# A change to a kernel

A Trainium2 kernel in Tile for eight cores. Each change is traced through the code before it is run; then its result is given, and at the end why.

## The inputs

From the reference program:

~~~python
kernel_name = 'mk_xattn_seq_d1_seqx_r8_1d617c'
~~~

The reference program's inputs, by name, type and shape, before any split over the cores:

~~~text
x: bfloat16 [64, 64, 256]
ctx_2048: bfloat16 [64, 64, 256]
L0_xattn_ln1_w: bfloat16 [256]
L0_xattn_ln1_b: bfloat16 [256]
L0_xattn_ln2_w: bfloat16 [256]
L0_xattn_ln2_b: bfloat16 [256]
L0_xattn_maa_x: bfloat16 [256]
L0_xattn_maa_w1: bfloat16 [256, 160]
L0_xattn_maa_w2: bfloat16 [5, 32, 256]
L0_xattn_maa_stack: bfloat16 [5, 256]
L0_xattn_time_decay: bfloat16 [256]
L0_xattn_decay_w1: bfloat16 [256, 64]
L0_xattn_decay_w2: bfloat16 [64, 256]
L0_xattn_faaaa: bfloat16 [32, 8]
L0_xattn_Wr: bfloat16 [256, 256]
L0_xattn_Wk: bfloat16 [256, 256]
L0_xattn_Wv: bfloat16 [256, 256]
L0_xattn_Wg: bfloat16 [256, 256]
L0_xattn_Wo: bfloat16 [256, 256]
L0_xattn_gn_w: bfloat16 [256]
L0_xattn_gn_b: bfloat16 [256]
L0_xattn_ffn_maa_k: bfloat16 [256]
L0_xattn_ffn_maa_r: bfloat16 [256]
L0_xattn_ffn_Wk: bfloat16 [256, 256]
L0_xattn_ffn_Wr: bfloat16 [256, 256]
L0_xattn_ffn_Wv: bfloat16 [256, 256]
~~~

## The kernel

This version passes the check below. Parts that the changes do not touch are left out, as marked.

~~~python
import heapq
from contextlib import ExitStack
import einops
import numpy as np
import ml_dtypes
from concourse import mybir
from concourse.kernels.custom_comms.operand import get_peer_info
from concourse.libnrt import PhysicalAddress
A = mybir.ActivationFunctionType
O = mybir.AluOpType
BF = mybir.dt.bfloat16
F32 = mybir.dt.float32
# ... lines 13 to 18 left out
def _consts():
    p = np.arange(128)
    same = (p[:, None] // 8 == p[None, :] % 16).astype(np.float32)
    ident = np.eye(128, dtype=np.float32)
    cen = same * ((p[:, None] % 8 == p[None, :] // 16) - 0.125)
    l2 = np.zeros((128, 2, 2, 16), np.float32)
    sd = np.zeros((128, 2, 128), np.float32)
    vc = np.zeros((128, 2, 32), np.float32)
    sel = np.zeros((128, 2, 128), np.float32)
    for e in range(2):
        l2[:, e, e, :] = p[:, None] // 8 == np.arange(16)[None, :]
# ... lines 30 to 34 left out
    mask = np.zeros((128, 4, 64), np.float32)
    for i in range(4):
        mask[32 * i : 32 * i + 32, i, :] = 1.0
    return ident, np.concatenate([a.reshape(128, -1) for a in (same, cen, l2, sd, vc, sel, mask)], axis=1)
class View:
# ... lines 40 to 44 left out
    def rearrange(self, pat, **kw):
        return View(self.tile, self.part, einops.rearrange(self.ids, pat, **kw), self.chain + [("rearrange", (pat,), kw)])
    def to_broadcast(self, shape):
        ids = np.broadcast_to(self.ids, [1] + list(shape[1:]))
        return View(self.tile, self.part, ids, self.chain + [("to_broadcast", (shape,), {})])
    def bitcast(self, dt):
        return View(self.tile, self.part, self.ids, self.chain + [("bitcast", (dt,), {})])
    def real(self):
        ap = self.tile.real()
        for f, a, kw in self.chain:
            ap = getattr(ap, f)(*a, **kw)
        return ap
    @property
    def cols(self):
        return self.ids.size
    @property
    def shape(self):
        return (len(self.part),) + self.ids.shape[1:]
class Logical:
    def __init__(self, pool, shape, dt, name, psum):
        self.pool, self.shape, self.dt, self.name, self.psum = pool, shape, dt, name, psum
        self.handle = None
        self.log = []
        self.free = int(np.prod(shape[1:]))
        self.users = 0
    def real(self):
        if self.handle is None:
            if self.psum:
                self.handle = self.pool.tile(self.shape, self.dt, name=self.name, tag="ps")
            else:
                self.handle = self.pool.tile(self.shape, self.dt, name=self.name)
        return self.handle
    def __getitem__(self, k):
        ids = np.arange(self.free).reshape([1] + list(self.shape[1:]))
        return View(self, range(self.shape[0]), ids, [])[k]
class Group:
    def __init__(self):
# ... lines 82 to 90 stand in the diff
    def add(self, eng, cost, emit, writes, reads, group=None, dma=0.0):
        op = Op()
# ... lines 93 to 98 stand in the diff
                t = v.tile
                p0, p1 = v.part[0], v.part[-1] + 1
                mask = np.zeros(t.free, bool)
                mask[v.ids.ravel()] = True
                for o, w, q0, q1, m in t.log:
                    if o is op:
                        continue
                    if t.psum and not w and not write and o.eng != eng:
                        op.pred.add(o)
                    elif (w or write) and q0 < p1 and p0 < q1 and (m & mask).any():
                        if group is not None and o.group is group:
                            continue
                        op.pred.add(o)
                t.log.append((op, write, p0, p1, mask))
                if t.psum and t not in op.ps_in:
                    op.ps_in.append(t)
                    t.users += 1
        if group is not None:
            group.size += 1
        self.ops.append(op)
        return op
    def schedule(self, banks=8):
        for op in self.ops:
# ... lines 122 to 130 stand in the diff
        fills = []
        free = {e: 0.0 for e in ("PE", "ACT", "DVE", "POOL", "SP")}
        ready = {e: [] for e in free}
        times = [0.0]
# ... lines 135 to 141 stand in the diff
        last = -1.0
        while times:
            t = heapq.heappop(times)
            assert t < 300.0, "schedule is stuck"
            if t <= last + 1e-9:
                continue
            last = t
            again = True
            while again:
                again = False
                for e in free:
                    if free[e] > t + 1e-9:
                        continue
                    nb = sum(b <= t + 1e-9 for b in bank_free)
                    best = None
                    for op in ready[e]:
                        if op.ready > t + 1e-9:
                            continue
                        if sum(x not in users for x in op.ps_in) > nb:
                            continue
                        if best is None or key(op) < key(best):
                            best = op
                    if best is None:
                        if e == "PE" and fill.left < 0 and len(order) < len(self.ops):
# ... lines 166 to 172 stand in the diff
                        continue
# ... lines 174 to 185 stand in the diff
                    for x in op.ps_in:
                        if x not in users:
                            users[x] = [x.users, bank_free.index(min(bank_free)), 0.0]
                            bank_free[users[x][1]] = 1e9
                        u = users[x]
                        u[0] -= 1
                        u[2] = max(u[2], done)
                        if not u[0]:
                            bank_free[u[1]] = u[2]
                            heapq.heappush(times, u[2])
                    for s in op.succ:
                        s.left -= 1
                        s.ready = max(s.ready, end if e == "PE" and s.eng == "PE" else done)
                        if not s.left:
                            ready[s.eng].append(s)
                    heapq.heappush(times, done)
                    order.append(op)
                    if op is fill:
                        op.left = -1
                    again = True
# ... lines 206 to 212 stand in the diff
        with self.tc.manual_schedule(engines={E.PE, E.DVE, E.Activation, E.Pool, E.SP}):
            for op in order:
                if op.group is not None:
                    g = op.group
                    g.done += 1
                    op.emit(g.done == 1, g.done == g.size)
                else:
                    op.emit()
class Rec:
    def __init__(self, prog, name, eng):
        self.prog, self.name, self.eng = prog, name, eng
    def cost(self, f, out, ins, kw):
        n = out.cols
        vs = [out] + ins
        ps = any(v.tile.psum for v in vs)
        wide = any(v.tile.dt != BF for v in vs if v.cols > 1)
        ptr = sum(v.cols == 1 for v in ins) if n > 1 else 0
        if f == "dma_start":
            return 0.5 if self.name == "POOL" else 0.4
# ... lines 232 to 245 stand in the diff
            return 0.335
# ... lines 247 to 253 stand in the diff
            grp = kw.pop("group", None)
            views = [a for a in list(args) + list(kw.values()) if isinstance(a, View)]
            fn = getattr(self.eng, f)
            R = lambda a: a.real() if isinstance(a, View) else a
            pw = {"pw": O.pow in args}
            if f == "dma_start":
                outs_ = [views[0]] if isinstance(args[0], View) else []
                c, nb = self.cost(f, views[0], [], {}), views[0].cols * len(views[0].part) * 2 / 330e3
                return self.prog.add(self.name, c, lambda: fn(*[R(a) for a in args]), outs_, views[len(outs_) :], dma=nb)
            c = self.cost(f, views[0], views[1:], pw)
            if grp is not None:
                em = lambda start, stop: fn(*[R(a) for a in args], start=start, stop=stop, skip_group_check=True)
# ... lines 266 to 274 stand in the diff
    V, G, S, T = Rec(prog, "DVE", nc.vector), Rec(prog, "POOL", nc.gpsimd), Rec(prog, "ACT", nc.scalar), Rec(prog, "PE", nc.tensor)
    SY = Rec(prog, "SP", nc.sync)
    on = lambda name: V if ON[name] in "DV" else G
    w = {k[len(PRE):]: v for k, v in ins.items() if k.startswith(PRE)}
    ident_np, cst_np = _consts()
    NCST = cst_np.shape[1]
    ident_d = nc.inline_tensor(ident_np.astype(ml_dtypes.bfloat16), name="ident_c")
    cst_d = nc.inline_tensor(cst_np.astype(ml_dtypes.bfloat16), name="cst_c")
    with ExitStack() as es:
        sb = es.enter_context(tc.sbuf_pool(name="sb", bufs=1))
        ps = es.enter_context(tc.psum_pool(name="ps", bufs=8))
        count = [0]
        class Pool_:
            def tile(self, shape, dt, name):
                count[0] += 1
                return Logical(sb, shape, dt, "%s_%d" % (name, count[0]), False)
        cp = hp = Pool_()
        def psum(name, shape, dt=F32):
            return Logical(ps, shape, dt, name, True)
        def mm(g, out, lhsT, rhs):
            T.matmul(out, lhsT, rhs, group=g)
        def tiles(g, quads):
            outs_, reads = [q[0] for q in quads], [a for q in quads for a in q[1:]]
            cost = 0.012 + 0.00051 * quads[0][2].cols
            def go(start, stop):
                for o, l, r in quads:
                    nc.tensor.matmul(o.real(), l.real(), r.real(), start=start, stop=stop, skip_group_check=True)
            if g is None:
                prog.add("PE", cost, lambda: go(True, True), outs_, reads)
            else:
                prog.add("PE", cost, go, outs_, reads, group=g)
        def tr(out, in_, idn):
            T.transpose(out, in_, idn)
        xf = ins["x"][:, :, :].flatten_outer_dims()
        X0 = cp.tile([128, 4, 256], BF, name="X0")
        SY.dma_start(X0[:], xf.rearrange("(p i) e -> p i e", i=4))
        ident = cp.tile([128, 128], BF, name="ident")
        SY.dma_start(ident[:], ident_d[:, :])
        vecs = ["ln1_w", "ln1_b", "maa_x", "time_decay"], ["faaaa", "gn_w", "gn_b", "ln2_w", "ln2_b", "ffn_maa_k", "ffn_maa_r"]
        VR = [cp.tile([2 * len(v), 128], BF, name="VR%d" % n) for n, v in enumerate(vecs)]
        def load_vec(eng, name):
            g = 0 if name in vecs[0] else 1
            n = vecs[g].index(name)
            src = w[name][:] if name != "faaaa" else w[name][:, :].rearrange("h s -> (h s)")
            eng.dma_start(VR[g][2 * n : 2 * n + 2, :], src.rearrange("(c p) -> c p", c=2))
        for name in vecs[0]:
            load_vec(SY, name)
        ctx = ins["ctx_2048"]
        S0R = cp.tile([8, 2560], BF, name="S0R")
        G.dma_start(S0R[:], ctx[:, 0:10, :].rearrange("b s e -> b (s e)"))
        w1n = cp.tile([128, 2, 160], BF, name="w1n")
        SY.dma_start(w1n[:], w["maa_w1"][:, :].rearrange("(c p) f -> p c f", c=2))
        W2r = cp.tile([96, 256], BF, name="W2r")
        SY.dma_start(W2r[:], w["maa_w2"][0:3].rearrange("n f e -> (n f) e"))
        W2s = cp.tile([64, 256], BF, name="W2s")
        SY.dma_start(W2s[:], w["maa_w2"][3:5].rearrange("n f e -> (n f) e"))
        WN = {}
        def load_w(name):
            WN[name] = cp.tile([128, 2, 256], BF, name=name + "n")
            SY.dma_start(WN[name][:], w[name][:, :].rearrange("(c p) f -> p c f", c=2))
        dw1 = cp.tile([128, 2, 64], BF, name="dw1")
        SY.dma_start(dw1[:], w["decay_w1"][:, :].rearrange("(c p) f -> p c f", c=2))
        dw2 = cp.tile([64, 256], BF, name="dw2")
        SY.dma_start(dw2[:], w["decay_w2"][:, :])
        for name in ["Wk", "Wv", "Wr", "Wg"]:
            load_w(name)
        for name in vecs[1]:
            load_vec(G, name)
        cst = cp.tile([128, NCST], BF, name="cst")
        SY.dma_start(cst[:], cst_d[:, :])
        for name in ["Wo", "ffn_Wk", "ffn_Wr", "ffn_Wv"]:
            load_w(name)
        xt = cp.tile([128, 4, 256], BF, name="xt")
        SY.dma_start(xt[:], xf.rearrange("(Q p) e -> p Q e", p=128))
        BO = cst[:, 0:128]
        CENP = cst[:, 128:256]
        L2 = lambda dd: cst[:, 256 + 32 * dd : 288 + 32 * dd]
        SD = lambda i, dd: cst[32 * i : 32 * i + 32, 320 + 128 * dd : 448 + 128 * dd]
        VC = lambda c: cst[:, 576 + 32 * c : 608 + 32 * c]
        SEL = lambda c: cst[:, 640 + 128 * c : 768 + 128 * c]
        MASK = cst[:, 896:1152].rearrange("p (i q) -> p i q", i=4)
        bcol = cp.tile([128, 2], F32, name="bcol")
        V.memset(bcol[:], 0.0)
        V.memset(bcol[96:97, 0:1], 20.0)
        V.memset(bcol[64:65, 1:2], 20.0)
        warm = cp.tile([128, 1], F32, name="warm")
        S.activation(warm[:], bcol[:, 0:1], A.Tanh)
        nhalf = cp.tile([128, 1], F32, name="nhalf")
        G.memset(nhalf[:], -0.5)
        w1a = cp.tile([128, 2, 162], BF, name="w1a")
        w1b = cp.tile([128, 2, 162], BF, name="w1b")
        for ww in (w1a, w1b):
            V.memset(ww[:, :, 96:97], 0.0)
            V.memset(ww[:, :, 161:162], 0.0)
        W2 = cp.tile([97, 5, 256], BF, name="W2")
        V.memset(W2[:], 0.0)
        zero = cp.tile([128, 128], BF, name="zero")
        V.memset(zero[:], 0.0)
        Wx = [hp.tile([128, 2, 512], F32, name="Wx") for _ in range(2)]
        for h in range(2):
            V.memset(Wx[h][:].rearrange("p c (n m) -> p (c n) m", m=16)[:, :, 0:1], 0.0)
        vt_ = []
        VRp = cp.tile([14, 128], BF, name="VRp")
        G.tensor_copy(VRp[:].rearrange("n (d h) -> n h d", d=8), VR[1][:].rearrange("n (h d) -> n h d", d=8))
        for g, rows in enumerate((VR[0], VR[1], VRp)):
            n = rows.shape[0]
            pv = psum("pv", [128, n], BF)
            T.transpose(pv[:], rows[:], ident[0:n, 0:n])
            vec = cp.tile([128, n], F32, name="vec%d" % g)
            S.activation(vec[:], pv[:], A.Copy)
            vt_.append(vec)
        def vc_(name, c, n=1):
            g = 0 if name in vecs[0] else 1
            k = 2 * vecs[g].index(name) + c
            return vt_[2 if name in ("gn_w", "gn_b") else g][:, k : k + n]
        ex = cp.tile([128, 10], F32, name="ex")
        for n, name in enumerate(["maa_x", "ffn_maa_k", "ffn_maa_r"]):
            S.activation(ex[:, 2 * n : 2 * n + 2], vc_(name, 0, 2), A.Copy, bias=1.0, scale=-1.0)
        S.activation(ex[:, 6:10], vc_("gn_w", 0, 4), A.Copy, scale=0.5)
        pst = psum("pst", [128, 2, 2, 8], BF)
        for sx_ in range(2):
            for c in range(2):
                T.transpose(pst[:, c, sx_, :], S0R[:, 256 * sx_ + 128 * c : 256 * sx_ + 128 * c + 128], ident[0:8, 0:8])
        stE = cp.tile([128, 2, 2, 8], BF, name="stE")
        S.activation(stE[:], pst[:], A.Copy)
        for c in range(2):
            for ww, sc in ((w1a, ex[:, c : c + 1]), (w1b, vc_("maa_x", c))):
                S.activation(ww[:, c, 0:96], w1n[:, c, 0:96], A.Copy, scale=sc)
                S.activation(ww[:, c, 97:161], w1n[:, c, 96:160], A.Copy, scale=sc)
        for n in range(5):
            r0 = 32 * (n % 3)
            (V if n < 3 else G).tensor_copy(W2[r0 : r0 + 32, n, :], (W2r if n < 3 else W2s)[r0 : r0 + 32, :])
        G.dma_start(W2[96:97, 0:3, :], w["maa_stack"][0:3, :].rearrange("(o n) e -> o n e", o=1))
        G.dma_start(W2[64:65, 3:5, :], w["maa_stack"][3:5, :].rearrange("(o n) e -> o n e", o=1))
        pz = psum("dummy", [128, 128], BF)
        T.transpose(pz[:], zero[:], zero[:])
        prog.filler = prog.ops[-1]
        def wtrans(name):
# ... lines 413 to 419 stand in the diff
            p = wtrans(name)
            WT[name] = cp.tile([128, 2, 256], BF, name=name + "T")
            if perm:
                S.activation(WT[name][:].rearrange("p e (c d h) -> p (e c) h d", c=2, d=8), p[:].rearrange("p e (c h d) -> p (e c) h d", c=2, d=8), A.Copy)
            else:
                S.activation(WT[name][:], p[:], A.Copy)
        def prep_v():
            p = psum("pw", [128, 2, 256])
            for ec in range(2):
                for oc in range(2):
                    T.matmul(p[:, ec, 128 * oc : 128 * oc + 128], WN["Wv"][:, oc, 128 * ec : 128 * ec + 128], CENP, start=True, stop=True)
            WT["Wv"] = cp.tile([128, 2, 256], BF, name="WvT")
            S.activation(WT["Wv"][:], p[:], A.Copy)
        def prep_scaled(name, pairs):
            p = wtrans(name)
            for key, sc in pairs:
                WT[key] = cp.tile([128, 2, 256], BF, name=key + "T")
                for c in range(2):
                    S.activation(WT[key][:, c, :], p[:, c, :], A.Copy, scale=sc(c))
        st = [dict() for _ in range(2)]
        def rsqrt(var, n, tag, scale=None, dst=None):
            vv = hp.tile([128, n], F32, name="vv" + tag)
            y = hp.tile([128, n], F32, name="y" + tag)
            t = hp.tile([128, n], F32, name="t" + tag)
            V.tensor_scalar(vv[:], var, EPS, None, O.add)
            V.tensor_scalar(y[:].bitcast(I32), vv[:].bitcast(I32), -0.5, float(0x5F3759DF), O.mult, O.add)
            for it in range(2):
                V.tensor_tensor(t[:], y[:], y[:], O.mult)
                V.scalar_tensor_tensor(t[:], t[:], -0.5, vv[:], O.mult, O.mult)
                V.scalar_tensor_tensor(y[:] if it == 0 or dst is None else dst, t[:], 1.5, y[:], O.add, O.mult)
            return y
        def shift_in(h, XB, sidx):
            z = XB[:].rearrange("p c i (b m) -> p c i b m", b=4)
            V.tensor_copy(z[:, :, 0, :, 1:16], z[:, :, 4, :, 0:15])
            G.tensor_copy(z[:, :, 0, :, 0], stE[:, :, sidx, 4 * h : 4 * h + 4])
        def s_ln1():
            bs = cp.tile([128, 4, 6], F32, name="bs1")
            mv = cp.tile([128, 4, 2], F32, name="mv1")
# ... lines 458 to 462 left out
            xh = cp.tile([128, 4, 256], BF, name="xh1")
            p = psum("ptr", [128, 2, 4, 128], BF)
            for j in range(4):
                V.tensor_scalar(xh[:, j, :], X0[:, j, :], mv[:, j, 0:1], rs[:, j : j + 1], O.subtract, O.mult)
                for c in range(2):
                    T.transpose(p[:, c, j, :], xh[:, j, 128 * c : 128 * c + 128], ident[:])
            for h in range(2):
                st[h]["XB"] = hp.tile([128, 2, 5, 64], BF, name="XB1")
            for h in range(2):
                XB = st[h]["XB"]
                for c in range(2):
                    S.activation(XB[:, c, 1:5, :], p[:, c, :, 64 * h : 64 * h + 64], A.Identity, bias=vc_("ln1_b", c), scale=vc_("ln1_w", c))
# ... lines 475 to 479 left out
        def s_w1(h):
# ... lines 481 to 483 left out
            for g, (lo, n) in enumerate(((0, 97), (97, 65))):
# ... lines 485 to 491 left out
                S.activation(t[:], pt[:], A.Tanh, bias=bcol[0:n, g : g + 1])
                d["t"].append(t)
        def s_mix(h, n):
# ... lines 495 to 503 left out
            if ON[key] == "D":
# ... lines 505 to 509 left out
            if n == 4:
                x4 = hp.tile([128, 2, 4, 64], BF, name="x4")
                on("x4").tensor_tensor(x4[:], m[:].rearrange("p c (i q) -> p c i q", i=4), d["XB"][:, :, 1:5, :], O.add)
                m = x4[:].rearrange("p c i q -> p c (i q)")
            d["m%d" % n] = m
        def proj(h, n, name):
# ... lines 516 to 518 left out
            for src in ("x", "m")[n == 4 :]:
                for oc in range(2):
                    for ec in range(2):
                        rhs = XN(h, ec) if src == "x" else d["m%d" % n][:, ec, :]
                        mm(g, p[:, oc, :], WT[name][:, ec, 128 * oc : 128 * oc + 128], rhs)
            return p
        def s_decay(h):
# ... lines 526 to 530 left out
            for c in range(2):
                mm(g, p1[:], dw1[:, c, :], d["m1"][:, c, :])
# ... lines 533 to 538 left out
            E = hp.tile([128, 2, 10, 64], BF, name="E")
            for c in range(2):
                S.activation(E[:, c, 0:10:3, :], p2[:, c, :].rearrange("p (i q) -> p i q", i=4), A.Exp, bias=vc_("time_decay", c))
            V.tensor_tensor(E[:, :, 1:5:3, :], E[:, :, 0:4:3, :], E[:, :, 3:7:3, :], O.add)
            V.tensor_tensor(E[:, :, 8, :], E[:, :, 6, :], E[:, :, 9, :], O.add)
            V.tensor_tensor(E[:, :, 5, :], E[:, :, 1, :], E[:, :, 8, :], O.add)
            V.tensor_tensor(E[:, :, 2:8:5, :], E[:, :, 1:5:3, :], E[:, :, 6:10:3, :], O.add)
            D = hp.tile([128, 2, 12, 64], BF, name="D")
            V.memset(D[:, :, 0:12:11, :], 1.0)
            S.activation(D[:, :, 8:11, :], E[:, :, 7:10, :], A.Exp, scale=-1.0)
            S.activation(D[:, :, 1:8, :], E[:, :, 0:7, :], A.Exp, scale=-1.0)
            for c in range(2):
                src = E[:, c, 5:6, :].rearrange("p o (b m) -> p o b m", b=4)[:, :, :, 0:15].to_broadcast([128, 8, 4, 15])
                dst = Wx[h][:, c, :].rearrange("p (d b m) -> p d b m", d=8, b=4)[:, :, :, 1:16]
                S.activation(dst, src, A.Exp, scale=-1.0)
            d["D"] = D
# ... lines 555 to 569 left out
        def s_g(h):
            d = st[h]
            p = proj(h, 4, "Wg")
            th = hp.tile([128, 2, 256], BF, name="th")
            S.activation(th[:], p[:], A.Tanh, scale=0.5)
# ... lines 575 to 577 left out
            on("th").tensor_scalar(th[:], th[:], 1.0, 1.0, O.add, O.mult)
            iq = lambda z: z.rearrange("p c (i q) -> p c i q", i=4)
            on("g").tensor_tensor(d["g"][:].rearrange("p c (q i) -> p c i q", i=4), iq(th[:]), iq(zg[:]), O.mult)
        def s_kp(h):
            d = st[h]
            D, k, r = d["D"], d["k"], d["r"]
            KP = hp.tile([128, 2, 4, 64], BF, name="KP")
            V.tensor_tensor(KP[:], k[:], D[:, :, 8:12, :], O.mult)
            RP = hp.tile([128, 2, 4, 64], BF, name="RP")
            V.tensor_tensor(RP[:], r[:], D[:, :, 0:4, :], O.mult)
            d["KP"], d["RP"] = KP, RP
        def s_intra(h):
            d = st[h]
            D, k, r, v = d["D"], d["k"], d["r"], d["v"]
            QD = hp.tile([128, 2, 4, 64], BF, name="QD")
            on("QD").tensor_tensor(QD[:], r[:], k[:], O.mult)
            QS = hp.tile([128, 2, 3, 64], BF, name="QS")
            on("QS").tensor_tensor(QS[:], r[:, :, 1:4, :], k[:, :, 0:3, :], O.mult)
            kd = hp.tile([128, 2, 3, 64], BF, name="kd")
            on("kd").tensor_tensor(kd[:, :, 0:2, :], k[:, :, 0:2, :], D[:, :, 4:8:3, :], O.mult)
            on("kd").tensor_tensor(kd[:, :, 2, :], k[:, :, 0, :], D[:, :, 5, :], O.mult)
            Q2 = hp.tile([128, 2, 3, 64], BF, name="Q2")
            on("Q2").tensor_tensor(Q2[:, :, 0:2, :], r[:, :, 2:4, :], kd[:, :, 0:2, :], O.mult)
            on("Q2").tensor_tensor(Q2[:, :, 2, :], r[:, :, 3, :], kd[:, :, 2, :], O.mult)
            TD = hp.tile([128, 2, 4, 64], BF, name="TD")
            TS = hp.tile([128, 2, 3, 64], BF, name="TS")
            T2 = hp.tile([128, 2, 3, 64], BF, name="T2")
            pb = psum("pb", [128, 2, 4, 64])
            g = Group()
            for c in range(2):
                mm(g, pb[:, c].rearrange("p i q -> p (i q)"), UB[c], QD[:, c].rearrange("p i q -> p (i q)"))
            ed_ = hp.tile([128, 2, 4, 64], BF, name="ed")
            if ON["TD"] == "D":
                V.tensor_tensor(TD[:], pb[:], v[:], O.mult)
            else:
                S.activation(ed_[:], pb[:], A.Copy)
                on("TD").tensor_tensor(TD[:], ed_[:], v[:], O.mult)
            pb = psum("pb", [128, 2, 3, 64])
            g = Group()
            for c in range(2):
                mm(g, pb[:, c].rearrange("p i q -> p (i q)"), BO, QS[:, c].rearrange("p i q -> p (i q)"))
            es_ = hp.tile([128, 2, 3, 64], BF, name="es")
            if ON["TS"] == "D":
                V.tensor_tensor(TS[:], pb[:], v[:, :, 0:3, :], O.mult)
            else:
                S.activation(es_[:], pb[:], A.Copy)
                on("TS").tensor_tensor(TS[:], es_[:], v[:, :, 0:3, :], O.mult)
            pb = psum("pb", [128, 2, 3, 64])
            g = Group()
            for c in range(2):
                mm(g, pb[:, c].rearrange("p i q -> p (i q)"), BO, Q2[:, c].rearrange("p i q -> p (i q)"))
            e2_ = hp.tile([128, 2, 3, 64], BF, name="e2")
            if ON["T2"] == "D":
# ... lines 631 to 633 left out
            on("T2").tensor_tensor(T2[:, :, 0:2, :], e2_[:, :, 0:2, :], v[:, :, 0:2, :], O.mult)
            on("T2").tensor_tensor(T2[:, :, 2, :], e2_[:, :, 2, :], v[:, :, 0, :], O.mult)
            d["TD"], d["TS"], d["T2"] = TD, TS, T2
        def s_att0(h):
# ... lines 638 to 640 left out
            quad = lambda c, lo, rhs: tiles(ga, [(pa_[32 * j : 32 * j + 32, c, lo:256], ident[:, 32 * j : 32 * j + 32], rhs) for j in range(4)])
            for c in range(2):
                quad(c, 0, d["TD"][:, c].rearrange("p i q -> p (i q)"))
                quad(c, 64, d["TS"][:, c].rearrange("p i q -> p (i q)"))
                quad(c, 128, d["T2"][:, c, 0:2].rearrange("p i q -> p (i q)"))
                quad(c, 192, d["T2"][:, c, 2])
            d["patt"], d["ga"] = pa_, ga
        def s_aP(h, c):
# ... lines 649 to 652 left out
            for pair in range(2):
# ... lines 654 to 656 left out
                for n in range(2):
                    i = 2 * pair + n
                    src = px[n]
                    if i in VIA_ACT[c]:
                        src = hp.tile([128, 2, 256], BF, name="vb")
                        S.activation(src[:], px[n][:], A.Copy)
                    V.tensor_tensor(aP[:, 2 * i : 2 * i + 2, :], src[:], kp, O.mult)
            pA = psum("pA", [128, 8, 4, 16])
            g = Group()
            mm(g, pA[:, :, :, 0], ident[:], s0E[:, c, :, 4 * h : 4 * h + 4])
            a4 = aP[:].rearrange("p d (i b m) -> p d i b m", i=4, b=4)
            for i in range(4):
                mm(g, pA[:, :, :, 1:16], ident[:], a4[:, :, i, :, 0:15])
            d["pA%d" % c] = pA
            d["aP%d" % c] = aP
        def s_P(h, c):
            d = st[h]
            Sx = hp.tile([128, 8, 64], BF, name="Sx%d" % c)
            V.tensor_tensor_scan(Sx[:].rearrange("p d q -> p (d q)"), Wx[h][:, c, :], d["pA%d" % c][:].rearrange("p d b m -> p (d b m)"), 0.0, O.mult, O.add)
            P = d["aP%d" % c][:].rearrange("p d (i q) -> p d i q", i=4)
            V.tensor_tensor(
                P,
# ... lines 679 to 682 left out
            for dd in range(2):
                tiles(d["ga"], [(d["patt"][32 * j : 32 * j + 32, c, :], L2(dd), P[:, 2 * j + dd].rearrange("p i q -> p (i q)")) for j in range(4)])
        def s_gn(h):
# ... lines 686 to 690 left out
            if ON["ag"] != "D":
# ... lines 692 to 694 left out
            ag = hp.tile([128, 2, 256], BF, name="ag")
            iq = lambda z: z.rearrange("p c (i q) -> p c i q", i=4)
            on("ag").tensor_tensor(iq(ag[:]), iq(ae[:]), d["g"][:].rearrange("p c (q i) -> p c i q", i=4), O.mult)
            pvv = psum("pvar", [128, 64])
            for i in range(4):
                for c in range(2):
                    T.matmul(pvv[32 * i : 32 * i + 32, :], VC(c), sq[:, c, 64 * i : 64 * i + 64], start=(c == 0), stop=(c == 1))
# ... lines 702 to 710 left out
            for qt in range(2):
                q = hp.tile([128, 2, 128], BF, name="q")
                lo = slice(32 * qt, 32 * qt + 32)
                V.tensor_tensor(q[:].rearrange("p c (q i) -> p c i q", i=4), iq(prb[:])[:, :, :, lo], iq(ag[:])[:, :, :, lo], O.mult)
                d["q"].append(q)
        def s_wo(h, qt):
# ... lines 717 to 719 left out
            for c in range(2):
                mm(g, p[:], d["g"][:, c, 128 * qt : 128 * qt + 128], WT["Wo_b"][:, c, :])
            for c in range(2):
                mm(g, p[:], d["q"][qt][:, c, :], WT["Wo_w"][:, c, :])
            x2 = hp.tile([128, 256], BF, name="x2")
            V.tensor_tensor(x2[:], p[:], xt[:, 2 * h + qt, :], O.add)
            return x2
        def s_ln2(h, qt, x2):
# ... lines 728 to 733 left out
            G.tensor_scalar(ve[:], mv[:, 1:2], EPS, 1.0, O.add, O.mult)
            G.tensor_tensor(rs[:], ve[:], nhalf[:], O.pow)
# ... lines 736 to 739 left out
            G.tensor_copy(prv[:, :, :, 0], stE[:, :, 0, 4 * h + 2 * qt : 4 * h + 2 * qt + 2])
            for c in range(2):
                p = psum("ptr", [128, 128], BF)
                T.transpose(p[:], xh[:, 128 * c : 128 * c + 128], ident[:])
                if c == 0:
                    S.activation(cur[:, c, :], p[:], A.Identity, bias=vc_("ln2_b", c), scale=vc_("ln2_w", c))
                else:
                    V.tensor_scalar(cur[:, c, :], p[:], vc_("ln2_w", c), vc_("ln2_b", c), O.mult, O.add)
                V.tensor_copy(prv[:, c, :, 1:64], cur[:, c, :].rearrange("p (b t) -> p b t", b=2)[:, :, 0:63])
            return cur, prv
        def s_ffn(h, qt, x2, cur, prv, ot):
            sl = lambda c, k: cur[:, c, :] if k == 0 else prv[:, c].rearrange("p b t -> p (b t)")
            pk = psum("pkk", [128, 2, 128])
            g = Group()
            for k, nm in enumerate(("Fk_a", "Fk_b")):
                for oc in range(2):
                    for ec in range(2):
                        mm(g, pk[:, oc, :], WT[nm][:, ec, 128 * oc : 128 * oc + 128], sl(ec, k))
            rk = hp.tile([128, 2, 128], BF, name="rk")
            S.activation(rk[:], pk[:], A.Relu)
            kk = hp.tile([128, 2, 128], BF, name="kk")
            V.tensor_tensor(kk[:], rk[:], rk[:], O.mult)
            pr = psum("prr", [128, 256])
            g = Group()
            for k, nm in enumerate(("Fr_a", "Fr_b")):
                for ec in range(2):
                    mm(g, pr[:], sl(ec, k), WT[nm][:, ec, :])
            th2 = hp.tile([128, 256], BF, name="th2")
            S.activation(th2[:], pr[:], A.Tanh, scale=0.5)
            pkv = psum("pkv", [128, 256])
            g = Group()
            for c in range(2):
                mm(g, pkv[:], kk[:, c, :], WT["ffn_Wv"][:, c, :])
            fo = hp.tile([128, 256], BF, name="fo")
            V.scalar_tensor_tensor(fo[:], th2[:], 1.0, pkv[:], O.add, O.mult)
# ... lines 775 to 822 stand in the diff
            ps0 = psum("ps0", [128, 2, 8, 8], BF)
            for c in range(2):
                for dd in range(8):
                    src = S0R[:, 512 + 1024 * c : 1536 + 1024 * c].rearrange("b (p d) -> b p d", d=8)[:, :, dd]
                    T.transpose(ps0[:, c, dd, :], src, ident[0:8, 0:8])
            s0f = cp.tile([128, 2, 8, 8], F32, name="s0f")
            S.activation(s0f[:], ps0[:], A.Copy)
            t4 = cp.tile([128, 2, 4, 8], F32, name="t4")
            G.tensor_tensor(t4[:], s0f[:, :, 0:4, :], s0f[:, :, 4:8, :], O.add)
            G.tensor_tensor(t4[:, :, 0:2, :], t4[:, :, 0:2, :], t4[:, :, 2:4, :], O.add)
            G.tensor_tensor(t4[:, :, 2, :], t4[:, :, 0, :], t4[:, :, 1, :], O.add)
            G.tensor_scalar(t4[:, :, 3, :], t4[:, :, 2, :], -0.125, 1.0, O.mult, O.mult)
            G.tensor_tensor(s0E[:], s0f[:], t4[:, :, 3:4, :].to_broadcast([128, 2, 8, 8]), O.add)
        s_state()
        UBt = cp.tile([128, 2, 128], BF, name="UBt")
        for c in range(2):
            G.tensor_scalar(UBt[:, c, :], BO, vc_("faaaa", c), 1.0, O.mult, O.mult)
        UB = [UBt[:, c, :] for c in range(2)]
        prep_weight("Wk")
# ... lines 842 to 850 stand in the diff
        pwv = wtrans("ffn_Wv")
# ... lines 852 to 858 stand in the diff
            s_mix(h, 0)
            s_k(h)
            s_mix(h, 2)
            s_v(h)
            s_mix(h, 3)
            s_r(h)
            s_kp(h)
            s_mix(h, 4)
            s_aP(h, 0)
            s_aP(h, 1)
            s_intra(h)
            s_att0(h)
            s_P(h, 0)
            s_P(h, 1)
            s_g(h)
# ... lines 874 to 889 stand in the diff
~~~

## The check

Each version is built for the chip and then run in the instruction-level simulator with its race detector on. The run must end, and the outputs must be finite and agree with the reference within bounds. A version can fail by a data race, a semaphore race, a deadlock, NaN or inf, wrong values, a read of memory that it has not written, or a refusal by the build. The simulator fills memory that was never written with NaN and refuses most reads of bytes that still belong to an earlier tile. Tile gives a tile its slot at its first write; tiles of one tag take their slots in the order in which the code first writes them, while other ready work may be reordered; a deadlock over slots is found when the kernel is built.

## Change 1, to the kernel above

~~~diff
--- before.py
+++ after.py
@@ -82,9 +82,9 @@
         self.size = self.done = 0
         self.prev = None
 class Op:
-    __slots__ = ("n", "eng", "cost", "lat", "emit", "pred", "succ", "ps_in", "group", "prio", "left", "ready", "start", "bias", "dma", "what")
+    __slots__ = ("n", "eng", "cost", "lat", "emit", "pred", "succ", "ps_in", "group", "prio", "left", "ready", "start", "bias", "dma", "what", "rx")
 class Program:
-    SRC_LAT = {"PE": 0.2, "ACT": 0.2, "DVE": 0.11, "POOL": 0.11, "SP": 0.0}
+    SRC_LAT = {"PE": 0.2, "ACT": 0.2, "DVE": 0.11, "POOL": 0.11, "SP": 0.0, "SEND": 2.4}
     def __init__(self, tc):
         self.tc, self.ops, self.bias = tc, [], 0.0
         self.psums = []
@@ -93,6 +93,7 @@
         op.n, op.eng, op.cost, op.emit, op.group, op.dma = len(self.ops), eng, cost, emit, group, dma
         op.pred, op.succ, op.left, op.ready, op.bias = set(), [], 0, 0.0, self.bias
         op.ps_in = []
+        op.rx = 0.0
         op.what = writes[0].tile.name if writes else "out"
         for write, views in ((False, reads), (True, writes)):
             for v in views:
@@ -122,9 +123,10 @@
             for p in op.pred:
                 p.succ.append(op)
             op.left = len(op.pred)
+        rng = np.random.default_rng(SEED)
         for op in reversed(self.ops):
             tail = max((s.prio for s in op.succ), default=op.bias)
-            op.prio = tail + op.cost + op.dma + self.SRC_LAT[op.eng] + (2.2 if op.dma else 0.0)
+            op.prio = AMP * rng.random() + tail + op.cost + op.dma + op.rx + self.SRC_LAT[op.eng] + (2.2 if op.dma else 0.0)
         key = lambda op: (-op.prio, op.n)
         fill = self.filler
         fill.ps_in[0].users += 1
@@ -135,7 +137,7 @@
         bank_free = [0.0] * banks
         users = {}
         order = []
-        dma_t = 0.0
+        dma_t = rx_t = 0.0
         for op in self.ops:
             if not op.left:
                 ready[op.eng].append(op)
@@ -166,7 +168,7 @@
                             f = Op()
                             f.n, f.eng, f.cost, f.emit, f.group, f.start, f.what, f.prio, f.dma, f.bias = fill.n, e, fill.cost, fill.emit, None, t, fill.what, 0.0, 0.0, 0.0
                             fills.append(f)
-                            if t < 6.4:
+                            if t < 8.5:
                                 f.cost *= 1.63
                             free[e] = t + f.cost
                             heapq.heappush(times, free[e])
@@ -174,12 +176,17 @@
                     op = best
                     ready[e].remove(op)
                     op.start = t
-                    if e == "PE" and t < 6.4:
-                        op.cost = max(0.06, op.cost * 1.63)
+                    if e == "PE":
+                        if t < 8.5:
+                            op.cost = max(0.06, op.cost * 1.63)
+                        op.cost += min(max(0.1 - t + op.ready, 0.0), 0.1)
                     end = t + op.cost
                     free[e] = end
                     heapq.heappush(times, end)
                     done = end + self.SRC_LAT[e]
+                    if op.rx:
+                        rx_t = max(rx_t, end + 0.4) + op.rx
+                        done = rx_t + 0.15
                     if op.dma:
                         dma_t = max(dma_t, end + 0.9) + op.dma
                         done = dma_t + (0.9 if e == "SP" else 1.9)
@@ -206,7 +213,7 @@
         assert len(order) == len(self.ops), "schedule is stuck"
         order += fills
         order.sort(key=lambda o: (o.start, o.n))
-        self.length = max(o.start + o.cost for o in order)
+        self.length = max(max(o.start + o.cost for o in order), dma_t) + 1.7
         return order
     def emit(self, order):
         E = mybir.EngineType
@@ -232,14 +239,14 @@
         if out.tile.name == "dummy":
             return 0.06
         if self.name == "PE":
-            return 0.007 + (ins[1].cols if f == "matmul" else out.cols) * 0.00051
+            return (ins[1].cols if f == "matmul" else out.cols) * 0.00051
         if self.name == "ACT":
-            return 0.052 + 0.000833 * n + 0.093 * ptr
+            return 0.052 + 0.000833 * n + 0.093 * ptr + (0.0 if ps else 0.04)
         if self.name == "POOL":
             if kw.get("pw"):
                 return 0.35 + 0.16 * n
             fixed, rate = {"tensor_tensor": (0.06, 0.00205), "tensor_scalar": (0.1, 0.00095)}.get(f, (0.12, 0.00085))
-            return fixed + rate * n
+            return fixed + rate * n + 0.12 * ptr + (0.08 if wide else 0.045 if n <= 256 else 0.0)
         if f == "tensor_tensor_scan":
             return 0.068 + 0.00208 * n
         if f == "bn_stats":
@@ -247,7 +254,7 @@
         if f == "scalar_tensor_tensor":
             return 0.068 + 0.00116 * n
         if f in ("tensor_copy", "tensor_scalar", "memset"):
-            return 0.068 + 0.09 * ptr + (0.00104 if wide else 0.00052 if ps else 0.00026) * n
+            return 0.068 + 0.06 * ptr + (0.00104 if wide else 0.00052 if ps else 0.00026) * n
         return 0.068 + (0.00104 if wide else 0.00052) * n
     def __getattr__(self, f):
         def call(*args, **kw):
@@ -266,9 +273,10 @@
                 return self.prog.add(self.name, c, em, views[:1], views[1:], group=grp)
             return self.prog.add(self.name, c, lambda: fn(*[R(a) for a in args], **{k: R(a) for k, a in kw.items()}), views[:1], views[1:])
         return call
-VIA_ACT = ((1, 2, 3), (1, 2, 3))
-ON = {"m0": "D", "m1": "D", "m2": "D", "m3": "P", "m4": "P", "x4": "P", "QD": "P", "QS": "P", "kd": "P", "Q2": "P", "TD": "P", "TS": "P", "T2": "P", "ag": "P", "th": "P", "g": "P"}
-SKEW = 12.0
+VIA_ACT = ((0, 1, 2), (0, 3))
+ON = {"m0": "P", "m1": "D", "m2": "V", "m3": "P", "m4": "P", "x4": "P", "QD": "P", "QS": "V", "kd": "P", "Q2": "P", "TD": "P", "TS": "P", "T2": "P", "ag": "P", "th": "V", "g": "P"}
+BIAS = {"a": 3, "q0": 10, "q1": 10, "q2": 3, "q3": 8}
+SEED, AMP = 730, 0.3
 def kernel(tc, ins, outs):
     nc = tc.nc
     prog = Program(tc)
@@ -413,7 +421,10 @@
             p = psum("pw", [128, 2, 256], BF)
             for ec in range(2):
                 for oc in range(2):
-                    T.transpose(p[:, ec, 128 * oc : 128 * oc + 128], WN[name][:, oc, 128 * ec : 128 * ec + 128], ident[:])
+                    src = WN[name][:, oc, 128 * ec : 128 * ec + 128]
+                    if name == "Wo":
+                        src = src.rearrange("p (h d) -> p d h", d=8)
+                    T.transpose(p[:, ec, 128 * oc : 128 * oc + 128], src, ident[:])
             return p
         WT = {}
         def prep_weight(name, perm=False):
@@ -775,48 +786,51 @@
             V.tensor_tensor(ot, fo[:], x2[:], O.add)
         of = outs[0][:, :, :].flatten_outer_dims()
         ov = of.rearrange("(R Q p) e -> Q p R e", Q=4, p=128)
-        every = sb.tile([128, 8, 4, 256], BF, name="every")
-        ever = [Logical(sb, [128, 8, 256], BF, "every%d" % Q, False) for Q in range(4)]
-        for Q in range(4):
-            ever[Q].handle = every[:, :, Q, :]
-        coll = []
-        for Q in range(4):
-            G.memset(ever[Q][:].bitcast(F32), 0.0)
+        PARTS = [[0, 1], [2], [3]]
+        every = [sb.tile([128, 8, len(qs), 256], BF, name="every%d" % k) for k, qs in enumerate(PARTS)]
+        ever = [Logical(sb, [128, 8, len(qs), 256], BF, "every%d" % k, False) for k, qs in enumerate(PARTS)]
+        for k in range(len(PARTS)):
+            ever[k].handle = every[k]
         cc = []
         def enter():
-            cc.append(es.enter_context(tc.collective(replica_groups=[list(range(8))], shared_outs=[every[:]], sems=len(coll))))
+            cc.append(es.enter_context(tc.collective(replica_groups=[list(range(8))], shared_outs=[z[:] for z in every], sems=len(PARTS))))
         gate = Logical(sb, [128, 1], BF, "gate", False)
-        prog.add("POOL", 0.2, enter, [gate[:]] + [ever[Q][:] for Q in range(4)], [])
-        def s_out(ot, qs):
-            k = len(coll)
-            coll.append(qs)
+        prog.add("POOL", 0.2, enter, [gate[:]] + [z[:] for z in ever], [])
+        sent = []
+        def s_out(ot, k):
+            qs = PARTS[k]
             def send():
                 co = cc[0]
                 recv = co.sems[k]
-                here = [every[:, :, qs[0] : qs[-1] + 1, :]]
-                for arm in tc.SwitchCoreId([mybir.EngineType.Pool], n=128):
+                here = [every[k][:]]
+                first = not sent
+                sent.append(k)
+                for arm in tc.SwitchCoreId([mybir.EngineType.Pool, mybir.EngineType.SP], n=128):
                     me = arm.logical % 8
                     chip = [PhysicalAddress(arm.pa.node_id, arm.pa.rid, n) for n in range(8)]
                     at = {pa.to_logical() % 8: pa for pa in chip}
                     if me == 0:
-                        if k == 0:
-                            co.wait_entry_barrier(synchronizes=here)
+                        if first:
+                            co.wait_entry_barrier(synchronizes=[z[:] for z in every])
                         total = sum(get_peer_info(at[r], at[0]).peer_dma_mask.bit_count() for r in range(1, 8))
                         co.wait_inc(recv, total, acquire=here)
+                        for j, Q in enumerate(qs):
+                            nc.sync.dma_start(ov[Q][:, 0, :], ot[:, j, :].real())
+                        for j, Q in enumerate(qs):
+                            nc.sync.dma_start(ov[Q][:, 1:8, :], every[k][:, 1:8, j, :])
                     else:
                         peer = get_peer_info(at[me], at[0])
                         co.remote_dma(
-                            every[:, me, qs[0] : qs[-1] + 1, :],
+                            every[k][:, me, :, :],
                             ot[:].real(),
                             remote_sem=recv,
                             pid=peer.peer_pid,
                             routing_id=peer.peer_routing_id,
                             dma_engine_mask=peer.peer_dma_mask,
                         )
-            prog.add("POOL", 1.0, send, [ever[Q][:] for Q in qs], [ot[:], gate[:]], dma=0.5 * len(qs))
-            for j, Q in enumerate(qs):
-                SY.dma_start(ov[Q][:, 0, :], ot[:, j, :])
-                SY.dma_start(ov[Q][:, 1:8, :], ever[Q][:, 1:8, :])
+            prog.add("POOL", 0.6, send, [ever[k][:]], [ot[:], gate[:]]).rx = 1.5 * len(qs)
+            for Q in qs:
+                prog.add("SP", 0.4, lambda: None, [], [ever[k][:]], dma=1.4)
         s_ln1()
         s0E = cp.tile([128, 2, 8, 8], BF, name="s0E")
         def s_state():
@@ -842,9 +856,6 @@
         prep_v()
         prep_weight("Wr")
         prep_weight("Wg", True)
-        Wop = cp.tile([128, 2, 256], BF, name="Wop")
-        G.tensor_copy(Wop[:].rearrange("p o (c d h) -> p (o c) h d", c=2, d=8), WN["Wo"][:].rearrange("p o (c h d) -> p (o c) h d", c=2, d=8))
-        WN["Wo"] = Wop
         prep_scaled("Wo", [("Wo_w", lambda c: ex[:, 6 + c : 7 + c]), ("Wo_b", lambda c: ex[:, 8 + c : 9 + c])])
         prep_scaled("ffn_Wk", [("Fk_a", lambda c: ex[:, 2 + c : 3 + c]), ("Fk_b", lambda c: vc_("ffn_maa_k", c))])
         prep_scaled("ffn_Wr", [("Fr_a", lambda c: ex[:, 4 + c : 5 + c]), ("Fr_b", lambda c: vc_("ffn_maa_r", c))])
@@ -852,7 +863,7 @@
         WT["ffn_Wv"] = cp.tile([128, 2, 256], BF, name="ffnWvT")
         S.activation(WT["ffn_Wv"][:], pwv[:], A.Copy, scale=0.5)
         for h in range(2):
-            prog.bias = SKEW if h == 0 else 0.0
+            prog.bias = BIAS["a"] if h == 0 else 0.0
             s_w1(h)
             s_mix(h, 1)
             s_decay(h)
@@ -874,16 +885,15 @@
             s_gn(h)
             ot = hp.tile([128, 2, 256], BF, name="ot") if h == 0 else None
             for qt in range(2):
-                if h == 1:
-                    prog.bias = 1.5 - 1.5 * qt
+                prog.bias = BIAS["q%d" % (2 * h + qt)]
                 x2 = s_wo(h, qt)
                 cur, prv = s_ln2(h, qt, x2)
                 if h == 1:
                     ot = hp.tile([128, 1, 256], BF, name="ot")
                 s_ffn(h, qt, x2, cur, prv, ot[:, qt if h == 0 else 0, :])
                 if h == 1:
-                    s_out(ot, [2 + qt])
+                    s_out(ot, 1 + qt)
             if h == 0:
-                s_out(ot, [0, 1])
+                s_out(ot, 0)
         order = prog.schedule(8)
         prog.emit(order)
~~~

### Trace

1. The diff, in order.
 - `Op` gains slot `rx`, `SRC_LAT` gains "SEND", and `op.rx = 0.0` is set in `add`.
 - `op.prio` gains a random term and `op.rx`.
 - Modelled receive time `rx_t`, the PE cost rules, the cold limit of 8.5 and `self.length` change.
 - The cost tables change.
 - `VIA_ACT`, `ON`, `BIAS`, `SEED` and `AMP` are set, and `SKEW` goes.
 - `wtrans("Wo")` transposes a permuted source, and `Wop` goes.
 - `every` becomes three SBUF tiles and its memsets go. There are three collective semaphores.
 - The output DMAs move into core 0's arm on SP, and placeholder SP ops are added.
 - `s_out` takes a part number.

2. Is `rx` read anywhere before it is set? `add` sets it before returning. `.rx = 1.5 * len(qs)` then sets 3.0, 1.5, 1.5. Filler ops are bare `Op()` objects without `rx`, but they go only to `fills`. After that only `start`, `n`, `cost`, `group` and `emit` are read from them. "SEND" is never indexed. Nothing fails in Python here.

3. Can random priority break a dependency? An op enters `ready` only when `s.left` reaches 0, so priority chooses only among ops whose predecessors are already placed. The `rng` has a fixed seed, so all cores build the same order. `order.sort` uses `(o.start, o.n)`. Every predecessor has positive cost and `s.ready` is at least its end, so the sort keeps the order. The smallest PE cost is now cols * 0.00051, for instance 8 * 0.00051 = 0.00408, well above the 1e-9 tolerance.

4. PSUM banks: can the new order deadlock over the eight "ps" slots? A new tile needs `b <= t`. A bank is released as `bank_free[u[1]] = u[2]`, only after `u[0]` reaches zero, with `u[2]` the latest `done` of its users. Every user of the old tile therefore starts before the new tile's first writer and is emitted earlier. At the first trip all eight are 0.0. In the middle a ninth tile waits until one is again at or below `t`. The filler keeps one bank through its extra user, leaving seven. If no choice existed, a "schedule is stuck" assertion would fire. The printed numbers do not give the full simulation, but no op needs more banks at once than before: `px[0]`, `px[1]`, `pA` and `patt` are unchanged in count.

5. Accumulation groups under a new order: which matmul carries start? `op.emit(g.done == 1, ...)` gives it to the first emitted. In `s_att0` and `s_P` each `tiles` call writes partitions 0-31, 32-63, 64-95 and 96-127, so whichever comes first clears all four quadrants of the bank, and later columns overwrite once and then add. The Trainium skill (PSUM) says a matmul without `first_mm` overwrites where the bit is clear. `pA` starts with either full-partition matmul, and its columns 0 and 1:16 are disjoint. The order is harmless.

6. `VIA_ACT = ((0, 1, 2), (0, 3))`. For c=0, i=3 goes direct; for c=1, i=1 and i=2 do. Then `V.tensor_tensor(aP..., src[:], kp, O.mult)` has one PSUM input, `px[n]`. The line that makes `kp` is left out, but i=0 took the same direct path before. Staged i=0 gets its own `vb`, written by ACT before the read. Legal.

7. `ON`: `"m0": "P"` leaves the `== "D"` branch and takes the one m3 takes, whose lines are partly left out. `"m2": "V"` takes the same branch with `on` returning `V`, as "V" is in "DV". `QS` on V reads r and k in SBUF with equal start partitions. `th` on V is an SBUF op. No GpSimd op acquires a printed PSUM operand. Space: about 1 KiB per newly staged m per half, 4 KiB; `Wop` gives back 1 KiB and the two fewer `vb` give 2 KiB. Growth is near 1 KiB.

8. `Wo`: is the permutation the same? Before, Wop position c*128 + d*16 + h held h*8 + d. Now `src.rearrange("p (h d) -> p d h", d=8)` walks d outer (8), h inner (16), and index d*16 + h reads h*8 + d. First: 0 reads 0; index 1 reads 8; index 17 reads 9; index 127 reads 127. Equal. The operand has free dims [8, 16] with steps 1 and 8, all within a partition, 128 elements against 128 output partitions. `einops` on ids of shape (1, 128) gives (1, 8, 16). Whether the builder accepts a three-dimensional `in_` for a transpose is not on the page; the operand encoding takes several steps per the Trainium skill (SBUF). A small risk remains. Each source is written by its load, and `View.ids` still records the dependency on its 128 columns of `WN["Wo"]`.

9. Memsets gone: does anyone read unwritten bytes of `every`? Readers are only `every[k][:, 1:8, j, :]` in the `me == 0` arm. Writers are cores 1 to 7, each `every[k][:, me, :, :]`. For k=0 shape [128, 2, 256], matching `ot`; for k=1,2 [128, 1, 256]. Slots 1..7 with every j are covered; slot 0 is never read, because row 0 comes from `ot[:, j, :]`. Other cores no longer read it. The tiles are named in `shared_outs`, with no local write earlier; how that allocates them is builder behaviour.

10. Can a peer's write meet other use of core 0's buffer? No local op writes `every` now, and the pool has one slot per name. `wait_entry_barrier(synchronizes=[z[:] for z in every])` runs in the first emitted send, through `first = not sent`, even if part 1 were first. All sends depend on `gate`, so `cc[0]` exists.

11. Semaphores: `recv = co.sems[k]`, one per part, k = 0, 1, 2, each waited once for `total`, the sum of mask bit counts over seven peers. `sems=len(PARTS)` = 3. No two parts share one, so early increments of one part cannot fill another's count.

12. Output DMAs on SP: are they ordered behind arrival? The wait is `co.wait_inc(recv, total, acquire=here)` with `here` = `every[k][:]`, and the SP DMA then reads `every[k]`, a tracked read after the acquire. The switch names both Pool and SP. The `ot` read follows the V write in `s_ffn` likewise. Destinations: Q = 0, 1, 2, 3 each cover rows 0 and 1:8 once. The placeholder SP ops emit `None`. Cores 1 to 7 no longer write an output; earlier their rows 1:8 were zeros, so only core 0 held the gathered result.

13. Weighing: no certain fault appears. The riskiest new access is SP reading `every[k][:, 1:8, j, :]` without a memset beneath, closed by `co.wait_inc(recv, total, acquire=here)` and seven peers' writes. What is left is the builder's acceptance of the permuted transpose operand and of shared tiles with no earlier write. The forecast is that it passes.

Verdict before the run: it passes the check (chance of passing: 75 in 100).

### Result

The version was refused by the build.

~~~text
AssertionError: matmul: the stationary operand (lhsT) lowers to [[512, 128], [1, 8], [8, 16]], which must be a [K, M] pattern with exactly one free dimension (got 3 dims including the partition dim); slice or rearrange lhsT so its free dims merge (the compiler back end: "RHS AP can only have one free dimension")
~~~

## Trying a fix

The refused operand is `in_` of the transpose in `wtrans("Wo")`, which the build takes as the stationary one. In its pattern [512, 128] is a row of `WN["Wo"]` (2 * 256) over 128 partitions, [1, 8] is d and [8, 16] is h of the changed `rearrange("p (h d) -> p d h", d=8)`. Addresses run 0 to 7, then 8 steps back to 0 for no h: h is inner, so they run 0, 8, ..., 120, 1, 9; no single step gives that, and the two free dims cannot merge. Step 8 checked the permutation but left its legality open. A repair must supply permuted columns in contiguous form, since `Wo_w` and `Wo_b` must match the rows of `g` and `q`. The `Wop` copy does so. Other printed stationary operands have one free dim; `ps0`'s source is a plain step of 8.

~~~diff
--- before.py
+++ after.py
@@ -422,8 +422,5 @@
             for ec in range(2):
                 for oc in range(2):
-                    src = WN[name][:, oc, 128 * ec : 128 * ec + 128]
-                    if name == "Wo":
-                        src = src.rearrange("p (h d) -> p d h", d=8)
-                    T.transpose(p[:, ec, 128 * oc : 128 * oc + 128], src, ident[:])
+                    T.transpose(p[:, ec, 128 * oc : 128 * oc + 128], WN[name][:, oc, 128 * ec : 128 * ec + 128], ident[:])
             return p
         WT = {}
@@ -857,4 +854,7 @@
         prep_weight("Wr")
         prep_weight("Wg", True)
+        Wop = cp.tile([128, 2, 256], BF, name="Wop")
+        G.tensor_copy(Wop[:].rearrange("p o (c d h) -> p (o c) h d", c=2, d=8), WN["Wo"][:].rearrange("p o (c h d) -> p (o c) h d", c=2, d=8))
+        WN["Wo"] = Wop
         prep_scaled("Wo", [("Wo_w", lambda c: ex[:, 6 + c : 7 + c]), ("Wo_b", lambda c: ex[:, 8 + c : 9 + c])])
         prep_scaled("ffn_Wk", [("Fk_a", lambda c: ex[:, 2 + c : 3 + c]), ("Fk_b", lambda c: vc_("ffn_maa_k", c))])
~~~

Each `Wo` transpose again reads 128 contiguous columns, one free dim, from `Wop`, whose position d*16 + h holds h*8 + d, so the values match. `Wop` costs 1 KiB per partition, making the change's growth about 2 KiB. One more operation shifts the random priorities, but dependencies still hold. The build had not got past this refusal, so the three shared tiles without a local write and the SP reads inside the arm remain untested. Chance of passing: 72 in 100.

The patched version passed the check.

The run confirms that the flat `Wop` source is accepted and that the whole change otherwise passes; it was not run on a chip. The patch cures the fault. It gives up one part, dropping the Pool copy and its 1 KiB per partition; `V` could issue the copy. "Addresses run 0 to 7, then 8 steps back to 0 for no h" is false: they run 0, 8, ..., 120, 1. "In contiguous form" is stricter than the rule: the message asks for one free dim, and a single step other than 1 is accepted, as in the source of `ps0`.

## Why change 1 failed

The deciding rule comes from the message: `lhsT` must be `[K, M]` with exactly one free dimension. These two free dims would merge only if the outer step equalled inner step times inner count; here 1 is not 8 * 16 = 128. Before the change, the Pool copy into `Wop` did the permutation, in an instruction whose operands may have several dims, and kept each transpose source flat.

On a chip. The build refuses this version, so no program exists and nothing reaches a chip.

The trace in hindsight. Step 8 reached the line and even wrote the pattern, free dims [8, 16] with steps 1 and 8. It then let it through because "the operand encoding takes several steps". That describes operand encoding in general; it was taken as sufficient for lhsT. The step never asked which matmul operand `in_` becomes.

The printed code gave a hint. Printed stationary operands have one free dim: `ident[:, 32 * j : 32 * j + 32]`, `WN["Wv"][:, oc, 128 * ec : 128 * ec + 128]` and `d["q"][qt][:, c, :]`. Patterns with several free dims appear as moving operands, such as `a4[:, :, i, :, 0:15]`.

Step 8's index values within one block of 128 recount correctly; its formula for `Wop` leaves c*128 out of the source, which is c*128 + h*8 + d. Step 13 named the operand only as a remainder and ranked the `every` read above it, though the patched version passed with that read unchanged.

To carry over. When a change drops a staging copy and feeds a rearranged view to a TensorE transpose or as lhsT, write its free dims as step and count and check that they merge into one. Patterns accepted for the moving operand do not show that lhsT may have them.
